# A change to a kernel

A Trainium2 kernel in Tile for eight cores. Each change is traced through the code before it is run; then its result is given, and at the end why.

## The inputs

From the reference program:

~~~python
kernel_name = 'mk_flamingo_gated_d1_seqx_r4_ac154b'
~~~

The reference program's inputs, by name, type and shape, before any split over the cores:

~~~text
x: bfloat16 [8, 256, 256]
ctx_1024: bfloat16 [8, 77, 256]
mask_Bx1xSxS2_ff1: bfloat16 [8, 1, 256, 77]
g_xattn: bfloat16 [1]
g_ffn: bfloat16 [1]
L0_xattn_wq_w: bfloat16 [256, 256]
L0_xattn_wq_b: bfloat16 [256]
L0_xattn_wk_w: bfloat16 [256, 256]
L0_xattn_wk_b: bfloat16 [256]
L0_xattn_wv_w: bfloat16 [256, 256]
L0_xattn_wv_b: bfloat16 [256]
L0_xattn_wo_w: bfloat16 [256, 256]
L0_xattn_wo_b: bfloat16 [256]
L0_ffn_router_w: bfloat16 [256, 4]
L0_ffn_router_b: bfloat16 [4]
L0_ffn_w1: bfloat16 [4, 256, 1024]
L0_ffn_w3: bfloat16 [4, 256, 1024]
L0_ffn_w2: bfloat16 [4, 1024, 256]
~~~

## The kernel

This version passes the check below.

~~~python
import numpy as np
import concourse.bass as bass
import concourse.tile as tile
from concourse import mybir
from concourse.kernels.custom_comms.operand import get_peer_info
from concourse.libnrt import PhysicalAddress
BF = mybir.dt.bfloat16
F32 = mybir.dt.float32
ALU = mybir.AluOpType
ACTF = mybir.ActivationFunctionType
AX = mybir.AxisListType
S, D, K, H, HD, E, F = 256, 256, 77, 16, 16, 4, 1024
NEG = -1.0e9
EPS = 1e-5
BIG = 2.0**70
def input_shard_spec():
    mesh = ("core_a", "core_b", "hbm")
    return {
        "x": (mesh, None, None),
        "ctx_1024": (mesh, None, None),
        "mask_Bx1xSxS2_ff1": (mesh, None, None, None),
    }
def _rank0_peer(arm):
    base = arm.logical - arm.logical % 8
    pas = {}
    first = int(arm) % 128 // 8 * 8
    for p in range(first, first + 8):
        pa = PhysicalAddress.from_phys(p, node_id=arm.node_id_4)
        pas[pa.to_logical() - base] = pa
    assert sorted(pas) == list(range(8)), (arm, sorted(pas))
    peers = {r: get_peer_info(pas[r], pas[0]) for r in range(1, 8)}
    return arm.logical % 8, peers
def kernel(tc, ins, outs):
    nc = tc.nc
    out = outs[0]
    pools = []
    def pool(cm):
        pools.append(cm)
        return cm.__enter__()
    const = pool(tc.sbuf_pool(name="const", bufs=1))
    work = pool(tc.sbuf_pool(name="work", bufs=2))
    hp = pool(tc.sbuf_pool(name="hp", bufs=8))
    ps_s = pool(tc.psum_pool(name="ps_s", bufs=4))
    ps_t = pool(tc.psum_pool(name="ps_t", bufs=3))
    ps_m = pool(tc.psum_pool(name="ps_m", bufs=1))
    x_d, ctx_d, mask_d = ins["x"], ins["ctx_1024"], ins["mask_Bx1xSxS2_ff1"]
    x_sb = [const.tile([128, D], BF, name=f"x{t}") for t in range(2)]
    ctx_sb = const.tile([K, D], BF, name="ctx")
    mask_sb = const.tile([128, 2, K], BF, name="mask")
    wq, wk, wv, wo = [const.tile([128, 2, D], BF, name=n) for n in ("wq", "wk", "wv", "wo")]
    rowk = const.tile([128, D], BF, name="rowk")
    rowq = const.tile([1, D], BF, name="rowq")
    bqb = const.tile([128, D], BF, name="bqb")
    rows_b = const.tile([128, 2 * D + 8], BF, name="rows_b")
    rowv, rowo, rb, gg = rows_b[:, 0:D], rows_b[:, D:2 * D], rows_b[:, 2 * D:2 * D + 4], rows_b[:, 2 * D + 4:2 * D + 6]
    rw = const.tile([128, 2, E], BF, name="rw")
    w1 = [const.tile([128, 2, F], BF, name=f"w1_{e}") for e in range(E)]
    w3 = [const.tile([128, 2, F], BF, name=f"w3_{e}") for e in range(E)]
    w2 = [const.tile([128, 8, D], BF, name=f"w2_{e}") for e in range(E)]
    ident = const.tile([128, 128], BF, name="ident")
    bd8 = const.tile([128, 8], BF, name="bd8")
    bd = const.tile([128, 8, K], BF, name="bd")
    ones = const.tile([128, 128], BF, name="ones")
    mhalf = const.tile([128, 1], F32, name="mhalf")
    vaug = const.tile([K, H, HD + 1], BF, name="vaug")
    warm = const.tile([128, 512], BF, name="warm")
    every = [const.tile([128, 8, D], BF, name=f"every{t}") for t in range(2)]
    lg = [const.tile([128, 8], F32, name=f"lg{t}") for t in range(2)]
    top = [const.tile([128, 16], F32, name=f"top{t}") for t in range(2)]
    tg = const.tile([128, 1], F32, name="tg")
    tf = const.tile([128, 1], F32, name="tf")
    cT = const.tile([128, 2, K], BF, name="cT")
    kT = [const.tile([128, K], BF, name=f"kT{g}") for g in range(2)]
    kbd = [const.tile([128, 8, K], BF, name="kbd0")] + [const.tile([128, 4, K], BF, name=f"kbd1{c}") for c in "ab"]
    zb = const.tile([128, 2, K], BF, name="zb")
    zc = const.tile([128, K], F32, name="zc")
    mr = const.tile([128, K], F32, name="mr")
    mask2 = const.tile([128, 2, K], F32, name="mask2")
    dstd = [const.tile([128, 128], BF, name=f"dstd{t}") for t in range(2)]
    phalf = const.tile([128, 1], F32, name="phalf")
    nident = const.tile([128, 128], BF, name="nident")
    lns = const.tile([128, 4, 9], F32, name="lns")
    wob = const.tile([128, D], F32, name="wob")
    xb = [const.tile([128, D], F32, name=f"xb{t}") for t in range(2)]
    x1 = [const.tile([128, D], F32, name=f"x1_{t}") for t in range(2)]
    xnT2 = [const.tile([128, 2, 128], BF, name=f"xnT2_{t}") for t in range(2)]
    gate = [const.tile([128, E], F32, name=f"gate{t}") for t in range(2)]
    acc = [const.tile([128, D], F32, name=f"acc{t}") for t in range(2)]
    res = [const.tile([128, D], BF, name=f"res{t}") for t in range(2)]
    mm = nc.tensor.matmul
    V, A, P = nc.vector, nc.scalar, nc.gpsimd
    def wview(w):
        return w[:, :].rearrange("(k p) n -> p k n", p=128)
    def bank(p, tag, dt=F32):
        return p.tile([128, 512 if dt is F32 else 1024], dt, name=tag, tag=tag)
    def row(w):
        return ins[w][:].unsqueeze(0)
    def dummy(n, cols=512):
        for _ in range(n):
            mm(warm_ps[:, 0:cols], warm[:, 0:128], warm[:, 0:cols], start=True, stop=True)
    def loads_early():
        nc.sync.dma_start(out=x_sb[0][:], in_=x_d[0, 0:128, :])
        A.dma_start(out=ctx_sb[:], in_=ctx_d[0, :, :])
        nc.sync.dma_start(out=wk[:], in_=wview(ins["L0_xattn_wk_w"]))
        A.dma_start(out=wq[:], in_=wview(ins["L0_xattn_wq_w"]))
        nc.sync.dma_start(out=mask_sb[:], in_=mask_d[0, 0, :, :].rearrange("(t p) k -> p t k", p=128))
        A.dma_start(out=x_sb[1][:], in_=x_d[0, 128:256, :])
        experts = [(w[e][:], ins[f"L0_ffn_{n}"][e, :, :].rearrange("(k p) n -> p k n", p=128)) for e in range(E)
                   for w, n in ((w1, "w1"), (w3, "w3"), (w2, "w2"))]
        rest = [(gg[0:1, 0:1], row("g_xattn")), (wv[:], wview(ins["L0_xattn_wv_w"])),
                (rowv[0:1, :], row("L0_xattn_wv_b")), experts[0], experts[1], (rowo[0:1, :], row("L0_xattn_wo_b")),
                (wo[:], wview(ins["L0_xattn_wo_w"])), experts[2], (gg[0:1, 1:2], row("g_ffn")),
                (rb[0:1, :], row("L0_ffn_router_b")), (rw[:], wview(ins["L0_ffn_router_w"]))] + experts[3:]
        for dst, src in rest:
            nc.sync.dma_start(out=dst, in_=src)
    def ln_stats(src, i):
        V.bn_stats(lns[:, i, 0:6], src)
        return ln_aggr(i)
    def ln_aggr(i):
        mv = work.tile([128, 2], F32, name="mv", tag="mv")
        V.bn_aggr(mv[:], lns[:, i, :])
        return mv
    def power(mv, e):
        rs = work.tile([128, 1], F32, name="rs", tag="rs", bufs=6)
        P.tensor_tensor(rs[:], mv[:, 1:2], e[:], op=ALU.pow)
        return rs
    def transpose2(src, dst, eng, p, tag):
        tp = bank(p, tag, BF)
        for k in range(2):
            nc.tensor.transpose(tp[:, k * 128:(k + 1) * 128], src[:, k * 128:(k + 1) * 128], ident[:])
        eng(dst.rearrange("p k n -> p (k n)"), tp[:, 0:256])
    ex = [work.tile([128, H, K], BF, name="ex", tag="ex") for _ in range(2)]
    eT = [work.tile([K, H, 128], BF, name="eT", tag="eT") for _ in range(2)]
    qT = [work.tile([128, 2, 128], BF, name="qT", tag="qT") for _ in range(2)]
    cx, sp, nms = {}, {}, {}
    xnT = {}
    def q_in(t, xn):
        xnT[t] = work.tile([128, 2, 128], BF, name="xnT", tag="xnT")
        transpose2(xn, xnT[t][:], A.copy if t else V.tensor_copy, *((ps_t, "t") if t else (ps_m, "m")))
    qps = {}
    def query(t, g0, n, bias=False):
        if (t, g0) not in qps:
            qps[t, g0] = bank(ps_t, "t"), [True]
        q, first = qps[t, g0]
        for g in range(g0, g0 + n):
            o, w = q[:, g * 128:(g + 1) * 128], slice(g * 128, (g + 1) * 128)
            for lhs, rhs in ([(bqb[:, w], dstd[t][:])] if bias else [(wq[:, k, w], xnT[t][:, k, :]) for k in range(2)]):
                mm(o, lhs, rhs, start=first[0], stop=False, skip_group_check=True)
                first[0] = False
    def query_out(t, g0, n):
        q = qps[t, g0][0]
        A.copy(qT[t][:, g0:g0 + n, :].rearrange("p g n -> p (g n)"), q[:, g0 * 128:(g0 + n) * 128])
    CH = [(0, 0, 2), (0, 2, 4), (0, 6, 4), (0, 10, 4), (0, 14, 2), (1, 0, 4), (1, 4, 4), (1, 8, 4), (1, 12, 4)]
    def s_mm(i, zero=True):
        t, h0, n = CH[i]
        sp[i] = ps_s.tile([128, n, K], F32, name="s", tag="s")
        h = h0
        while h < h0 + n:
            tile0, end = (0, 8) if h < 8 else (8, 12) if h < 12 else (12, 16)
            m = min(h0 + n, end)
            mm(sp[i][:, h - h0:m - h0, :], qT[t][:, h // 8, :], kbd[(0, 8, 12).index(tile0)][:, h - tile0:m - tile0, :],
               start=(h == h0), stop=False, skip_group_check=True)
            h = m
        if zero:
            s_zero(i)
    def s_zero(i):
        t, _, n = CH[i]
        mm(sp[i][:], ident[:], zb[:, t, :].unsqueeze(1).broadcast_to([128, n, K]), start=False, stop=True,
           skip_group_check=True)
    def s_max(*ih):
        for i, h in ih:
            if i not in nms:
                nms[i] = work.tile([128, 4], BF, name="nm", tag="nm", bufs=5)
            V.tensor_tensor_reduce(out=sp[i][:, h, :], in0=sp[i][:, h, :], in1=mask2[:, CH[i][0], :], scale=1.0,
                                   scalar=-3.0e38, op0=ALU.mult, op1=ALU.max, accum_out=nms[i][:, h:h + 1])
    def s_sub(i):
        n = CH[i][2]
        mm(sp[i][:], nident[:], nms[i][:, 0:n].unsqueeze(2).broadcast_to([128, n, K]), start=False, stop=True,
           skip_group_check=True)
    def s_exp(i):
        t, h, n = CH[i]
        A.activation(ex[t][:, h:h + n, :], sp[i][:], ACTF.Exp)
    sc = const.tile([128, 4, K], F32, name="sc")
    scm = const.tile([128, 4], F32, name="scm")
    def pool_scores():
        P.tensor_tensor(sc[:], sc[:], mask2[:, 1, :].unsqueeze(1).broadcast_to([128, 4, K]), op=ALU.mult)
    def pool_max():
        V.tensor_reduce(scm[:], sc[:], axis=AX.X, op=ALU.max)
    def pool_sub():
        P.tensor_tensor(sc[:], sc[:], scm[:].unsqueeze(2).broadcast_to([128, 4, K]), op=ALU.subtract)
    etp = {}
    def s_tr(i):
        t, h, n = CH[i]
        etp[i] = bank(ps_t, "t", BF)
        for j in range(n):
            nc.tensor.transpose(etp[i][:K, j * 128:(j + 1) * 128], ex[t][:, h + j, :], ident[:])
    def s_evac(eng, i):
        t, h, n = CH[i]
        eng(eT[t][:, h:h + n, :].rearrange("p h n -> p (h n)"), etp[i][:K, 0:n * 128])
    def s_av(i):
        t, h0, n = CH[i]
        for h in range(h0, h0 + n):
            c, j = (h // 8, h % 8) if t == 0 else (2, h)
            if j == 0:
                cx[c] = bank(ps_t, "t") if c == 1 else bank(ps_m, "m")
            mm(cx[c][:, j * 17:(j + 1) * 17], eT[t][:, h, :], vaug[:, h, :], start=True, stop=True)
    st2, cns, ops, xn2 = {}, {}, {}, {}
    rcs = {}
    def ctx_view(c):
        n = 8 if c < 2 else H
        return cx[c][:, 0:n * 17].rearrange("p (h d) -> p h d", h=n), n
    def t_recip(c):
        v, n = ctx_view(c)
        rcs[c] = work.tile([128, n], F32, name="rc", tag="rc", bufs=3)
        V.reciprocal(rcs[c][:], v[:, :, HD])
    def t_norm(c):
        v, n = ctx_view(c)
        cns[c] = work.tile([128, n, HD], BF, name="cn", tag="cn", bufs=3)
        V.tensor_tensor(cns[c][:], v[:, :, 0:HD], rcs[c][:].unsqueeze(2).broadcast_to([128, n, HD]), op=ALU.mult)
    cTt = [work.tile([128, 2, 128], BF, name="cTt", tag="cTt") for _ in range(2)]
    ctp = {}
    def t_tr_half(c):
        ctp[c] = bank(ps_t, "t", BF) if c else bank(ps_m, "m", BF)
        nc.tensor.transpose(ctp[c][:, 0:128], cns[c][:].rearrange("p h d -> p (h d)"), ident[:])
        A.copy(cTt[0][:, c, :], ctp[c][:, 0:128])
    def t_wo_half(c):
        mm(ops[0][:, 0:D], cTt[0][:, c, :], wo[:, c, :], start=(c == 0), stop=(c == 1))
    def t_tr(t):
        transpose2(cns[2][:].rearrange("p h d -> p (h d)"), cTt[1][:], V.tensor_copy, ps_t, "t")
    def t_wo(t):
        ops[t] = bank(ps_t, "t")
        for k in range(2):
            mm(ops[t][:, 0:D], cTt[t][:, k, :], wo[:, k, :], start=(k == 0), stop=(k == 1))
    def t_x1(t):
        V.tensor_tensor(x1[t][:], ops[t][:, 0:D], xb[t][:], op=ALU.add)
    def t_stats(t):
        st2[t] = ln_stats(x1[t][:], 2 + t)
        st2[t] = st2[t], power(st2[t], mhalf)
    def t_xn(t):
        mv, rs = st2[t]
        xn2[t] = work.tile([128, D], BF, name="xn", tag="xn")
        V.tensor_scalar(xn2[t][:], x1[t][:], mv[:, 0:1], rs[:], op0=ALU.subtract, op1=ALU.mult)
    def t_xc(t):
        mv, _ = st2[t]
        xn2[t] = work.tile([128, D], BF, name="xc", tag="xn")
        V.tensor_scalar(xn2[t][:], x1[t][:], mv[:, 0:1], None, op0=ALU.subtract)
    def t_diag(t):
        dg[t] = work.tile([128, 128], BF, name="dg", tag="dg")
        V.tensor_scalar(dg[t][:], ident[:], st2[t][1][:], None, op0=ALU.mult)
    def t_xcT(t):
        tp = bank(ps_t, "t")
        for k in range(2):
            mm(tp[:, k * 128:(k + 1) * 128], xn2[t][:, k * 128:(k + 1) * 128], dg[t][:], start=True, stop=True)
        V.tensor_copy(xnT2[t][:].rearrange("p k n -> p (k n)"), tp[:, 0:256])
    def t_xnT(t):
        transpose2(xn2[t], xnT2[t][:], V.tensor_copy, ps_t, "t")
    lps, dg = {}, {}
    def r_mm(t):
        lps[t] = bank(ps_m, "m") if t else bank(ps_t, "t")
        for k in range(2):
            mm(lps[t][:, 0:E], xnT2[t][:, k, :], rw[:, k, :], start=(k == 0), stop=False)
        mm(lps[t][:, 0:E], ones[:], rb, start=False, stop=True)
        if t == 0:
            mm(lps[t][:, 8:9], ones[:], gg[:, 1:2], start=True, stop=True)
    half = [const.tile([128, 1], F32, name=f"half{t}") for t in range(2)]
    th = [const.tile([128, E], F32, name=f"th{t}") for t in range(2)]
    rep = [const.tile([128, 8], F32, name=f"rep{t}") for t in range(2)]
    sel = [const.tile([128, E], F32, name=f"sel{t}") for t in range(2)]
    def r_gate1(t):
        V.tensor_copy(lg[t][:, 0:E], lps[t][:, 0:E])
        V.max(top[t][:, 0:8], lg[t][:])
    def r_gate2(t):
        V.tensor_copy(top[t][:, 8:10], top[t][:, 0:2])
        V.tensor_scalar(half[t][:], top[t][:, 0:1], top[t][:, 1:2], -0.5, op0=ALU.add, op1=ALU.mult)
        if t == 0:
            A.activation(tf[:], lps[t][:, 8:9], ACTF.Tanh)
        A.activation(th[t][:], lg[t][:, 0:E], ACTF.Tanh, bias=half[t][:])
    def r_gate3(t):
        V.match_replace(rep[t][:], top[t][:, 8:16], lg[t][:], 3.0e38)
        V.tensor_scalar(th[t][:], th[t][:], 1.0, tf[:], op0=ALU.add, op1=ALU.mult)
    def r_gate4(t):
        V.tensor_scalar(sel[t][:], rep[t][:, 0:E], 1.0e38, 0.5, op0=ALU.is_gt, op1=ALU.mult)
        V.tensor_tensor(gate[t][:], sel[t][:], th[t][:], op=ALU.mult)
    hs, eos, abs_ = {}, {}, {}
    def f_ab(u):
        t, e, c = u
        ab = ps_s.tile([128, 2, 256], F32, name="s", tag="s")
        for i, w in enumerate((w1[e], w3[e])):
            for j in range(2):
                f0 = (2 * c + j) * 128
                for k in range(2):
                    mm(ab[:, i, j * 128:(j + 1) * 128], w[:, k, f0:f0 + 128], xnT2[t][:, k, :], start=(k == 0),
                       stop=(k == 1))
        abs_[u] = ab
    def f_h(u):
        ab = abs_[u]
        sl = hp.tile([128, 256], BF, name="sl", tag="sl")
        A.activation(sl[:], ab[:, 0, :], ACTF.Silu)
        h = hp.tile([128, 256], BF, name="h", tag="h")
        V.tensor_tensor(h[:], sl[:], ab[:, 1, :], op=ALU.mult)
        hs[u] = h
    def f_w2(u):
        t, e, c = u
        if c == 0:
            eos[t, e] = bank(ps_m, "m") if e % 2 else bank(ps_t, "t")
        ep = eos[t, e]
        for j in range(2):
            mm(ep[:, 0:D], hs[u][:, j * 128:(j + 1) * 128], w2[e][:, 2 * c + j, :], start=(c == 0 and j == 0),
               stop=(c == 3 and j == 1))
        if c == 3:
            src = x1[t] if e == 0 else acc[t]
            dst = res[t] if e == E - 1 else acc[t]
            V.scalar_tensor_tensor(dst[:], ep[:, 0:D], gate[t][:, e:e + 1], src[:], op0=ALU.mult, op1=ALU.add)
    ET = mybir.EngineType
    with tc.manual_schedule(engines={ET.PE, ET.Activation, ET.DVE, ET.Pool, ET.SP}):
        nc.scalar.preload_act_table_set("exp_and_others")
        V.memset(ident[:], 0.0)
        V.memset(bd8[:], 0.25)
        V.memset(nident[:], 0.0)
        V.memset(rowk[:], 0.0)
        P.dma_start(out=rowq[:], in_=row("L0_xattn_wq_b"))
        P.dma_start(out=rowk[0:1, :], in_=row("L0_xattn_wk_b"))
        V.memset(warm[:], 0.0)
        V.memset(rows_b[:], 0.0)
        P.affine_select(out=ident[:], in_=ident[:], compare_op=ALU.not_equal, fill=1.0, base=0,
                        pattern=[[-1, 128]], channel_multiplier=1)
        P.affine_select(out=bd8[:], in_=bd8[:], compare_op=ALU.is_ge, fill=0.0, base=0,
                        pattern=[[-16, 8]], channel_multiplier=1)
        P.affine_select(out=bd8[:], in_=bd8[:], compare_op=ALU.is_ge, fill=0.0, base=15,
                        pattern=[[16, 8]], channel_multiplier=-1)
        P.affine_select(out=nident[:], in_=nident[:], compare_op=ALU.not_equal, fill=-1.0, base=0,
                        pattern=[[-1, 128]], channel_multiplier=1)
        loads_early()
        V.memset(ones[:], 1.0)
        V.memset(mhalf[:], -0.5)
        V.memset(phalf[:], 0.5)
        V.memset(lns[:], 0.0)
        V.memset(lns[:, :, 8:9], D * EPS)
        V.memset(vaug[:], 1.0)
        for t in range(2):
            V.memset(lg[t][:], -3.0e38)
            V.memset(top[t][:], -3.0e38)
        warm_ps = bank(ps_s, "s")
        dummy(4)
        cps = bank(ps_t, "t", BF)
        for k in range(2):
            nc.tensor.transpose(cps[:, k * 128:k * 128 + K], ctx_sb[:, k * 128:(k + 1) * 128], ident[:K, :K])
        A.copy(cT[:], cps[:, 0:256].rearrange("p (k n) -> p k n", k=2)[:, :, 0:K])
        bps = bank(ps_t, "t")
        mm(bps[:, 0:D], ones[0:1, :], rowq[:], start=True, stop=True)
        A.copy(bqb[:], bps[:, 0:D])
        mv0 = ln_stats(x_sb[0][:], 0)
        xc = [work.tile([128, D], BF, name="xc", tag="xc") for _ in range(2)]
        V.tensor_scalar(xc[0][:], x_sb[0][:], mv0[:, 0:1], None, op0=ALU.subtract)
        V.tensor_copy(bd[:], bd8[:].unsqueeze(2).broadcast_to([128, 8, K]))
        std = [power(mv0, phalf)]
        rs = [power(mv0, mhalf)]
        V.tensor_scalar(dstd[0][:], ident[:], std[0][:], None, op0=ALU.mult)
        q_in(0, xc[0])
        for g in range(2):
            kps = bank(ps_t, "t")
            mm(kps[:, 0:K], rowk[:, g * 128:(g + 1) * 128], ones[:, 0:K], start=True, stop=False)
            for k in range(2):
                mm(kps[:, 0:K], wk[:, k, g * 128:(g + 1) * 128], cT[:, k, :], start=False, stop=(k == 1))
            A.copy(kT[g][:], kps[:, 0:K])
        A.activation(mr[:], mask_sb[:, 0, :], ACTF.Copy, scale=rs[0][:])
        V.tensor_scalar(zb[:], mask_sb[:], 0.0, -BIG, op0=ALU.is_equal, op1=ALU.mult)
        def k_bd(eng, i, g, n):
            j = 0 if i < 2 else 4
            eng.tensor_tensor(kbd[i][:], kT[g][:].unsqueeze(1).broadcast_to([128, n, K]), bd[:, j:j + n, :], op=ALU.mult)
        k_bd(V, 0, 0, 8)
        V.scalar_tensor_tensor(mask2[:, 0, :], zb[:, 0, :], NEG / BIG / BIG, mr[:], op0=ALU.mult, op1=ALU.add)
        k_bd(P, 1, 1, 4)
        k_bd(P, 2, 1, 4)
        V.bn_stats(lns[:, 1, 0:6], x_sb[1][:])
        for g in range(2):
            query(0, g, 1, bias=True)
            query(0, g, 1)
            query_out(0, g, 1)
        dummy(1, 128)
        s_mm(0)
        s_mm(1)
        s_mm(2)
        tps = bank(ps_t, "t")
        mm(tps[:, 0:1], ones[:], gg[:, 0:1], start=True, stop=True)
        s_max((0, 0))
        mv1 = ln_aggr(1)
        std.append(power(mv1, phalf))
        A.activation(xc[1][:], x_sb[1][:], ACTF.Identity, bias=mv1[:, 0:1], scale=-1.0)
        A.activation(tg[:, 0:1], tps[:, 0:1], ACTF.Tanh)
        P.tensor_scalar(dstd[1][:], nident[:], std[1][:], None, op0=ALU.mult)
        rs.append(power(mv1, mhalf))
        P.tensor_scalar(zc[:], mask_sb[:, 1, :], 0.0, -NEG / BIG, op0=ALU.is_equal, op1=ALU.mult)
        P.tensor_scalar(mask2[:, 1, :], mask_sb[:, 1, :], rs[1][:], -1.0, op0=ALU.mult, op1=ALU.mult)
        P.tensor_tensor(mask2[:, 1, :], mask2[:, 1, :], zc[:], op=ALU.add)
        s_max((1, 0), (0, 1))
        s_sub(0)
        s_exp(0)
        s_mm(3)
        q_in(1, xc[1])
        P.memset(every[0][:].rearrange("p b c -> p (b c)").bitcast(mybir.dt.uint32), 0)
        s_max((1, 1), (2, 0), (1, 2), (2, 1), (1, 3))
        vps = bank(ps_m, "m")
        qps[1, 0] = vps[:, D:2 * D], [True]
        mm(vps[:K, 0:D], ones[:, 0:K], rowv[:], start=True, stop=False)
        for k in range(2):
            mm(vps[:K, 0:D], cT[:, k, :], wv[:, k, :], start=False, stop=(k == 1))
        s_sub(1)
        s_exp(1)
        s_mm(4)
        query(1, 0, 2)
        query(1, 0, 2, bias=True)
        query_out(1, 0, 2)
        s_max((3, 0), (2, 2), (3, 1), (2, 3))
        s_sub(2)
        s_exp(2)
        s_tr(0)
        s_tr(1)
        s_max((3, 2), (4, 0), (3, 3), (4, 1))
        s_evac(V.tensor_copy, 0)
        s_sub(3)
        s_exp(3)
        s_sub(4)
        s_exp(4)
        s_evac(V.tensor_copy, 1)
        s_mm(5, zero=False)
        s_tr(2)
        s_zero(5)
        A.activation(vaug[:, :, 0:HD], vps[:K, 0:D].rearrange("p (h d) -> p h d", h=H), ACTF.Copy, scale=tg[:K, 0:1])
        s_evac(V.tensor_copy, 2)
        s_tr(3)
        s_max((5, 0))
        s_evac(V.tensor_copy, 3)
        s_tr(4)
        s_evac(A.copy, 4)
        s_mm(8)
        A.copy(sc[:], sp[8][:])
        pool_scores()
        s_max((5, 1))
        s_av(0)
        s_av(1)
        s_av(2)
        t_recip(0)
        s_max((5, 2))
        s_av(3)
        s_av(4)
        t_recip(1)
        t_norm(0)
        t_norm(1)
        ops[0] = bank(ps_t, "t")
        mm(ops[0][:, D:2 * D], ones[:], rowo[:], start=True, stop=True)
        s_mm(6)
        A.activation(wob[:], ops[0][:, D:2 * D], ACTF.Copy, scale=tg[:, 0:1])
        P.tensor_tensor(xb[0][:], wob[:], x_sb[0][:], op=ALU.add)
        t_tr_half(0)
        s_max((6, 0), (5, 3), (6, 1))
        pool_max()
        pool_sub()
        s_max((6, 2))
        t_tr_half(1)
        s_mm(7)
        t_wo_half(0)
        t_wo_half(1)
        s_max((7, 0))
        t_x1(0)
        warm_ps = bank(ps_s, "s")
        dummy(1)
        s_sub(5)
        s_exp(5)
        s_max((6, 3))
        V.bn_stats(lns[:, 2, 0:6], x1[0][:])
        A.activation(ex[1][:, 12:16, :], sc[:], ACTF.Exp)
        s_tr(5)
        s_evac(A.copy, 5)
        s_max((7, 1))
        mv2 = ln_aggr(2)
        st2[0] = mv2, power(mv2, mhalf)
        P.tensor_tensor(xb[1][:], wob[:], x_sb[1][:], op=ALU.add)
        P.memset(every[1][:].rearrange("p b c -> p (b c)").bitcast(mybir.dt.uint32), 0)
        s_max((7, 2))
        t_xc(0)
        s_max((7, 3))
        t_diag(0)
        s_tr(8)
        s_sub(6)
        s_exp(6)
        s_sub(7)
        s_exp(7)
        s_av(5)
        nc.scalar.preload_act_table_set("silu_and_others")
        t_xcT(0)
        s_evac(V.tensor_copy, 8)
        s_tr(6)
        s_evac(V.tensor_copy, 6)
        units = [(t, e, c) for t in range(2) for e in range(E) for c in range(4)]
        LAG = 4
        for i in range(len(units) + LAG):
            if i < len(units):
                f_ab(units[i])
            if i == 0:
                s_av(8)
                s_tr(7)
                s_evac(V.tensor_copy, 7)
                r_mm(0)
            if i == 1:
                s_av(6)
                s_av(7)
                r_gate1(0)
            if i == 3:
                t_recip(2)
            if i == 4:
                t_norm(2)
                r_gate2(0)
            if i == 5:
                r_gate3(0)
            if i == 6:
                r_gate4(0)
            if i == 7:
                t_tr(1)
            if i == 9:
                t_wo(1)
                t_x1(1)
            if i == 10:
                t_stats(1)
            if i == 11:
                t_xn(1)
            if i == 13:
                t_xnT(1)
            if i == 14:
                r_mm(1)
            if i in (15, 16, 17, 18):
                (r_gate1, r_gate2, r_gate3, r_gate4)[i - 15](1)
            if i < len(units):
                f_h(units[i])
            if i >= LAG:
                f_w2(units[i - LAG])
    with tc.collective(replica_groups=[list(range(8))], shared_outs=[every[0][:], every[1][:]], sems=2) as cc:
        for arm in tc.SwitchCoreId([mybir.EngineType.Pool]):
            me, peers = _rank0_peer(arm)
            if not me:
                cc.wait_entry_barrier(synchronizes=[])
            for t in range(2):
                if me:
                    p = peers[me]
                    cc.remote_dma(every[t][:, me, :], res[t][:], remote_sem=cc.sems[t], pid=p.peer_pid,
                                  routing_id=p.peer_routing_id, dma_engine_mask=p.peer_dma_mask)
                else:
                    n = sum(p.peer_dma_mask.bit_count() for p in peers.values())
                    cc.wait_inc(cc.sems[t], n, acquire=[every[t][:]])
    for t in range(2):
        r = slice(t * 128, (t + 1) * 128)
        nc.sync.dma_start(out=out[0, r, :], in_=res[t][:])
        nc.sync.dma_start(out=out[1:8, r, :].rearrange("b p d -> p b d"), in_=every[t][:, 1:8, :])
    for cm in reversed(pools):
        cm.__exit__(None, None, None)
~~~

## The check

Each version is built for the chip and then run in the instruction-level simulator with its race detector on. The run must end, and the outputs must be finite and agree with the reference within bounds. A version can fail by a data race, a semaphore race, a deadlock, NaN or inf, wrong values, a read of memory that it has not written, or a refusal by the build. The simulator fills memory that was never written with NaN and refuses most reads of bytes that still belong to an earlier tile. Tile gives a tile its slot at its first write; tiles of one tag take their slots in the order in which the code first writes them, while other ready work may be reordered; a deadlock over slots is found when the kernel is built. The race detector takes semaphore waits and drains, with what follows from them, as order. Queue order serves between TensorE's matmuls and transposes, except in the row-tile case below; on another engine it does not order a compute instruction's write after an earlier compute instruction's read, whatever the distance. It also counts as data races, when nothing orders them, two engines on one PSUM bank and 32-partition quadrant, reads included; two matmuls from different row tiles of one tiling mode into one bank and quadrant; and two Pool instructions in which different Q7 cores both read or both write the same 16 partitions, the cores being counted from each operand's start partition. A wait on an engine's compute instruction covers its earlier compute instructions. Most reads of SBUF or PSUM bytes last written under another tensor's name are refused, padding included.

## Change 1, to the kernel above

~~~diff
--- before.py
+++ after.py
@@ -248,7 +248,7 @@
         dg[t] = work.tile([128, 128], BF, name="dg", tag="dg")
         V.tensor_scalar(dg[t][:], ident[:], st2[t][1][:], None, op0=ALU.mult)
     def t_xcT(t):
-        tp = bank(ps_t, "t")
+        tp = bank(ps_t, "t", BF)
         for k in range(2):
             mm(tp[:, k * 128:(k + 1) * 128], xn2[t][:, k * 128:(k + 1) * 128], dg[t][:], start=True, stop=True)
         V.tensor_copy(xnT2[t][:].rearrange("p k n -> p (k n)"), tp[:, 0:256])
@@ -492,6 +492,7 @@
         s_evac(V.tensor_copy, 8)
         s_tr(6)
         s_evac(V.tensor_copy, 6)
+        s_tr(7)
         units = [(t, e, c) for t in range(2) for e in range(E) for c in range(4)]
         LAG = 4
         for i in range(len(units) + LAG):
@@ -499,7 +500,6 @@
                 f_ab(units[i])
             if i == 0:
                 s_av(8)
-                s_tr(7)
                 s_evac(V.tensor_copy, 7)
                 r_mm(0)
             if i == 1:
~~~

### Trace

1. Hunk one: in `t_xcT`, `tp = bank(ps_t, "t")` becomes `bank(ps_t, "t", BF)`, so the tile is [128, 1024] bf16 instead of [128, 512] fp32. Tag "t" of `ps_t` is touched, which has three slots. Hunk two: `s_tr(7)` is issued right after `s_evac(V.tensor_copy, 6)`. Hunk three: `s_tr(7)` leaves trip i = 0 of the loop, where it stood between `s_av(8)` and `s_evac(V.tensor_copy, 7)`.

2. Size of the new tile. 1024 × 2 bytes is 2048 bytes per partition, and 512 × 4 bytes is also 2048. The slot stays one bank. The written columns 0:256 now take 512 bytes and remain inside it, so no space question arises.

3. Who writes `tp`? The line is `mm(tp[:, k * 128:(k + 1) * 128], xn2[t][...], dg[t][:], start=True, stop=True)`, with `mm = nc.tensor.matmul`. The right operand is `dg`, `ident` scaled per row by `rs`. It is a true multiplication, issued without transpose mode. The other BF banks, `tp` in `transpose2`, `cps`, `etp` and `ctp`, are all written by `nc.tensor.transpose`. This call would be the only plain matmul in the kernel with a bf16 PSUM output.

4. Is that output legal? The Trainium skill's PSUM page gives TensorE's writes on trn2 as fp32, transposes excepted, which write the input dtype uncast; bf16 matmul output belongs to the later chip. The TensorE page likewise gives fp32 accumulation into PSUM. The operand therefore breaks a dtype rule of the chip. The call is reached once, at `t_xcT(0)`, while the kernel is being traced, and no flag on the call requests a low-precision output. The builder's matmul code is not printed, so its exact check is not visible.

5. Would the numbers suffer if it were accepted? Each output column has one nonzero product, so nothing accumulates beyond exact zeros, and both k matmuls write disjoint columns with `start=True, stop=True`. The copy into `xnT2`, already BF, would round fp32 to bf16 anyway. Rounding one step earlier gives the same value. Wrong values are not the risk here; legality alone decides.

6. Read side: `V.tensor_copy(..., tp[:, 0:256])` reads 512 bytes from the bank start, all written by the two matmuls. VectorE may read any dtype from PSUM at element alignment. This access is fine.

7. Does the moved `s_tr(7)` have its data? It reads `ex[1][:, 12 - 4 + j, :]`, heads 8 to 11 of `CH[7]`, written by `s_exp(7)`. That call stands before `s_av(5)`, and Tile supplies the cross-engine wait. It also reads `ident`, long since final.

8. Slots of `ps_t` around the move. First writes run etp[8], `tp`, etp[6], etp[7], then `lps[0]`. With three slots, etp[7] waits for the slot of etp[8], or any earlier release. The reader of etp[8] is `s_evac(V.tensor_copy, 8)`, queued on VectorE behind `t_diag(0)` and the `xnT2` copy. Those need no TensorE work later than the two matmuls of `t_xcT`, which precede `s_tr(7)` on TensorE. Is there a cycle? None closes, because no VectorE work before that evacuation needs a later TensorE instruction.

9. First loop trip after the move: `f_ab(0)` takes an "s" slot in `ps_s`, `s_av(8)` reads `eT[1]` heads 12 to 15, then `s_evac(7)` copies etp[7] to heads 8 to 11. `r_mm(0)` takes tag "t" next; `tp` is free once its copy runs. At i = 1, `s_av(7)` reads the evacuated heads. The later "t" users, starting with `eos[0, 0]` at i = 4, follow in unchanged order; a middle trip such as i = 13 and the last, i = 35, are untouched.

10. Banks and ordering: each `ps_t` tile owns a bank, and `s_tr(7)` starts from partition 0 with the same `ident` as its neighbours, so no new row-tile pairing appears. `etp` keeps its name and tag. The reorder closes cleanly.

11. Weighing: the reorder only issues four transposes earlier, and step 8 finds no cycle. The fault is the plain matmul into a bf16 PSUM tile, met at build on every schedule, ahead of any run. Were the builder to accept it, step 5 shows the values would hold. The forecast is a build refusal over the output dtype of the matmul in `t_xcT(0)`.

Verdict before the run: the build refuses it (chance of passing: 22 in 100).

### Result

The version was refused by the build.

~~~text
AssertionError: matmul output must be fp32 out.dtype=bfloat16
~~~

## Trying a fix

Step 4 already finds it: the message's `out.dtype=bfloat16` is the dtype of `tp` in `t_xcT`, set by hunk one, and its `fp32` is what the builder demands of the plain `mm` there. Only that line is at fault; the move of `s_tr(7)` stands.

~~~diff
--- before.py
+++ after.py
@@ -249,5 +249,5 @@
         V.tensor_scalar(dg[t][:], ident[:], st2[t][1][:], None, op0=ALU.mult)
     def t_xcT(t):
-        tp = bank(ps_t, "t", BF)
+        tp = bank(ps_t, "t")
         for k in range(2):
             mm(tp[:, k * 128:(k + 1) * 128], xn2[t][:, k * 128:(k + 1) * 128], dg[t][:], start=True, stop=True)
~~~

With `tp` in fp32, every plain matmul writes fp32 again, and the copy into `xnT2` rounds to bf16. The earlier `s_tr(7)` was hidden by the refusal. Among three slots it takes that of `tp`, whose copy on VectorE needs only TensorE work issued before; `s_exp(7)` likewise needs only `s_sub(7)`, issued earlier. `lps[0]` then follows `etp[8]`. No cycle or unordered bank access appears, so passing is very likely. Chance of passing: 96 in 100.

The patched version passed the check.

The run confirms that with `tp` in fp32 the build accepts the kernel and that `s_tr(7)` passes in its new place, now the only change left; the patched version was not run on a chip. The patch cures the fault and adds no order. It gives up the bf16 tile of hunk one. No other place needs mending: the remaining bf16 PSUM tiles are written by transposes.

## Why change 1 failed

The Trainium skill's PSUM page gives the rule: on trn2 TensorE writes fp32 to PSUM, except transposes, which write the input dtype uncast. Before the change, `bank(ps_t, "t")` took its default `dt=F32`, so the diagonal product landed in fp32 and became bf16 only in the `V.tensor_copy` into `xnT2`.

On a chip. The build refuses this version, so no program exists and nothing reaches a chip.

The trace in hindsight. The forecast was right. Steps 3 and 4 decided it, and both hold.

Recounted: 2048 bytes for either tile, heads 8 to 11 for `CH[7]`, 36 trips with the last at i = 35, and `eos[0, 0]` first written at i = 4.

Step 4 left the builder's exact check open; the message settles it. The moved `s_tr(7)`, cleared in steps 7 to 10, stays in the patched version, which passed, so no second fault appeared there. Step 5's claim that the values would hold was not run.

To carry over. When a PSUM tile's dtype is changed to bf16, check which instruction writes it: on trn2 a transpose may write its input dtype there, but a plain matmul must write fp32, even when it multiplies by a diagonal to act as a scaled transpose.
